# A change to a kernel

A Trainium2 kernel in raw Bass. Each change is traced through the code before it is run; then its result is given, and at the end why.

## The inputs

From the reference program:

~~~python
kernel_name = 'mk_prb_d1_jaxref_r8_b42707'
_drawn_inputs = setup_inputs
def setup_inputs(seed: int=0):
    np.random.seed(seed)
    _w = jnp.asarray
    def _L0_attn_setup():
        import jax, jax.numpy as jnp
        import numpy as np
        B, T, D, R = (4, 256, 128, 32)
        key = jax.random.key(seed)
        kx, ku = jax.random.split(key)
        x = jax.random.normal(kx, (B, T, D), dtype=jnp.float32)
        U = jax.random.normal(ku, (D, R), dtype=jnp.float32) * 0.05
        return {'x': x, 'U': U}
    _L0_attn_in = _L0_attn_setup()
    def _L0_ffn_setup():
        import jax, jax.numpy as jnp
        import numpy as np
        B, S, H = (4, 256, 128)
        E, K = (8, 2)
        I_R, I_S = (4 * H, 8 * H)
        CAP_FACTOR = 1.25
        SCALE = 1.0
        key = jax.random.key(seed)
        ks = jax.random.split(key, 9)
        std = 0.02
        return {'x': jax.random.normal(ks[0], (B, S, H), jnp.float32), 'router_w': std * jax.random.normal(ks[1], (E, H), jnp.float32), 'rg': std * jax.random.normal(ks[2], (E, H, I_R), jnp.float32), 'ru': std * jax.random.normal(ks[3], (E, H, I_R), jnp.float32), 'rd': std * jax.random.normal(ks[4], (E, I_R, H), jnp.float32), 'sg': std * jax.random.normal(ks[5], (H, I_S), jnp.float32), 'su': std * jax.random.normal(ks[6], (H, I_S), jnp.float32), 'sd': std * jax.random.normal(ks[7], (I_S, H), jnp.float32)}
    _L0_ffn_in = _L0_ffn_setup()
    _d = {'L0_attn_x': _L0_attn_in['x'], 'L0_attn_U': _L0_attn_in['U'], 'L0_ffn_router_w': _L0_ffn_in['router_w'], 'L0_ffn_rg': _L0_ffn_in['rg'], 'L0_ffn_ru': _L0_ffn_in['ru'], 'L0_ffn_rd': _L0_ffn_in['rd'], 'L0_ffn_sg': _L0_ffn_in['sg'], 'L0_ffn_su': _L0_ffn_in['su'], 'L0_ffn_sd': _L0_ffn_in['sd']}
    _x0 = _d['L0_attn_x']
    _d['L0_attn_x'] = jax.random.normal(jax.random.fold_in(jax.random.key(seed), 1), (4, 512, 128), dtype=_x0.dtype)
    del _x0
    return _d
def setup_inputs(seed=0):
    import zlib
    import numpy as np
    out = dict(_drawn_inputs(seed))
    spreads = {}
    factors = {'L0_attn_U': 8.0,
     'L0_ffn_router_w': 8.0,
     'L0_ffn_rg': 8.0,
     'L0_ffn_ru': 8.0,
     'L0_ffn_rd': 8.0,
     'L0_ffn_sg': 6.802,
     'L0_ffn_su': 6.762,
     'L0_ffn_sd': 6.765}
    for name, (base, spread) in spreads.items():
        noise = np.random.default_rng([zlib.crc32(name.encode()), seed]).standard_normal(out[name].shape)
        drawn = base * np.exp(spread * noise) if base else spread * noise
        out[name] = jnp.asarray(drawn.astype(out[name].dtype))
    for name, factor in factors.items():
        out[name] = (out[name] * factor).astype(out[name].dtype)
    return out
~~~

## The kernel

This version passes the check below. Parts that the changes do not touch are left out, as marked.

~~~python
from contextlib import ExitStack
import concourse.bass as bass
from concourse import mybir
ALU = mybir.AluOpType
ACT = mybir.ActivationFunctionType
AX_X = mybir.AxisListType.X
F32 = mybir.dt.float32
F32R = mybir.dt.float32r
BF16 = mybir.dt.bfloat16
I32 = mybir.dt.int32
P = 128
LN_EPS = 1e-5
RMS_EPS = 1.1920928955078125e-07
CAP_FACTOR = 1.25
TOP_K = 2
def moe_attention_kernel(nc, x_in, U_in, rw_in, rg_in, ru_in, rd_in, sg_in, su_in, sd_in, out):
    B, S, D = x_in.shape
    R = U_in.shape[1]
    E, _, IR = rg_in.shape
    IS = sg_in.shape[1]
    assert D == P and S == 512 and R == 32 and TOP_K == 2
    T = B * S
    NT = T // P
    TG = S // P
    CAP = max(int(CAP_FACTOR * T / E), 1)
    CR = IR // P
    CS = IS // P
# ... lines 28 to 40 stand in the diff
    ORDER = [("block", b, c) for b in range(EARLY) for c in range(CS)]
    for e in range(E):
        ORDER += [("expert", e, c) for c in range(CR)]
        if e in SPREAD:
            ORDER.append(("block", B - 1, SPREAD.index(e)))
    ORDER += [("block", B - 1, c) for c in range(len(SPREAD), CS)]
    at = {chunk: q for q, chunk in enumerate(ORDER)}
    FIRST = at["block", WIDE[0], 0]
# ... lines 49 to 58 left out
    def closing_chunk(job):
        kind, i = job
        return at[kind, i, (CS if kind == "block" else CR) - 1]
# ... lines 62 to 66 left out
    def width(q):
        return S if ORDER[q][0] == "block" else CAP
# ... lines 69 to 72 left out
    slots_dram = nc.dram_tensor("slots_dram", (E * CAP, RW), F32).ap()
    routed_dram = nc.dram_tensor("routed_dram", (2 * T, D), F32).ap()
# ... lines 75 to 77 left out
    with ExitStack() as ctx:
        def sb(name, shape, dt=F32):
            return ctx.enter_context(nc.sbuf_tensor(name, shape, dt))
        def sem(name):
            return ctx.enter_context(nc.semaphore(name))
# ... lines 83 to 87 left out
        xnT_hi = sb("xnT_hi", [P, T], F32R)
        xnT_lo = sb("xnT_lo", [P, T], F32R)
        ident = sb("ident", [P, P])
# ... lines 91 to 93 left out
        ones_bf = sb("ones_bf", [P, P], BF16)
        ones_f = sb("ones_f", [P, P])
        e_ids = sb("e_ids", [P, E])
        e_ids_i = sb("e_ids_i", [P, E], I32)
# ... lines 98 to 102 left out
        place_i = sb("place_i", [P, NT], I32)
        place = sb("place", [P, 2, NT])
        later = sb("later", [P, NT])
        slot0_i = sb("slot0_i", [P, E, NT], I32)
        slot0 = sb("slot0", [P, E, NT])
        slot_end = sb("slot_end", [P, E, NT])
# ... lines 109 to 111 left out
        fold = sb("fold", [P, B, E])
# ... lines 113 to 148 left out
        sw_hi = sb("sw_hi", [P, 2, IS], F32R)
        sw_lo = sb("sw_lo", [P, 2, IS], F32R)
        sd = sb("sd", [P, CS, D])
# ... lines 152 to 166 left out
        xg = sb("xg", [P, XB, 3, RW])
        xgT_hi = sb("xgT_hi", [P, 2, CAP], F32R)
        xgT_lo = sb("xgT_lo", [P, 2, CAP], F32R)
        silu = sb("silu", [P, 2, S])
        hid_s = sb("hid_s", [P, CS, S])
        hid_hi = sb("hid_hi", [P, PARTS, S], F32R)
        hid_lo = sb("hid_lo", [P, PARTS, S], F32R)
        assert CS == 2 * TG and B % 2 == 0
        assert CS * D + 2 * CR * D <= T
        sd_hi, sd_lo = [t[:, 0:CS * D].rearrange("p (c d) -> p c d", c=CS) for t in (yL, yR)]
        rd_hi, rd_lo = [t[:, CS * D:CS * D + 2 * CR * D].rearrange("p (s c d) -> p s c d", s=2, c=CR)
                        for t in (yL, yR)]
        turned_out = sb("turned_out", [P, S])
        eo = sb("eo", [P, 2, 3, D])
        with ExitStack() as room:
            probs = room.enter_context(nc.sbuf_tensor("probs", [P, 2, TG, S], F32))
            ysq = room.enter_context(nc.sbuf_tensor("ysq", [R, 2, S], F32))
            norm_parts = room.enter_context(nc.sbuf_tensor("norm_parts", [P, S], F32R))
            lgT = room.enter_context(nc.sbuf_tensor("lgT", [P, S], F32))
        with ExitStack() as room:
            ew_more = room.enter_context(nc.sbuf_tensor("ew_more", [P, 2, 2, 2, IR], F32R))
            rd_more = room.enter_context(nc.sbuf_tensor("rd_more", [P, 2, 2, CR, D], F32R))
# ... lines 189 to 203 stand in the diff
        rank_ps = bank[5][:, rank_cols].rearrange("p (e t) -> p e t", e=E)
        tot_ps = bank[5][:, NT * 3 * E:NT * 4 * E]
        x_in_s = [sem(f"x_loaded{g}") for g in range(B)]
        rw_loaded, U_loaded = sem("rw_loaded"), sem("U_loaded")
        sw_loaded = [sem(f"sw_loaded{h}") for h in range(2)]
# ... lines 209 to 212 left out
        xg_padded = sem("xg_padded")
        slots_emptied = sem("slots_emptied")
        scattered = sem("scattered")
        eo_written = [sem(f"eo_written{i}") for i in range(2)]
        routed_loaded = [[sem(f"routed_loaded{k}{g}") for g in range(B)] for k in range(2)]
        row2_copied = sem("row2_copied")
# ... lines 219 to 225 stand in the diff
        dve_const = sem("dve_const")
        dve_step = sem("dve_step")
        ve_ready = sem("ve_ready")
        root_ready = sem("root_ready")
        rstd_ready, nmr_ready = sem("rstd_ready"), sem("nmr_ready")
        xn_ready = sem("xn_ready")
        xn_ready_act = sem("xn_ready_act")
        rwT_zeroed = sem("rwT_zeroed")
        rwT_turned, rwT_hi_s, rwT_ready = sem("rwT_turned"), sem("rwT_hi_s"), sem("rwT_ready")
        U_hi_s, U_ready = sem("U_hi_s"), sem("U_ready")
        xnT_turned, xnT_hi_s, xnT_ready = sem("xnT_turned"), sem("xnT_hi_s"), sem("xnT_ready")
# ... lines 237 to 247 left out
        sw_hi_s, sw_ready = sem("sw_hi_s"), sem("sw_ready")
# ... lines 249 to 251 left out
        gate_done, chunk_done = sem("gate_done"), sem("chunk_done")
        silu_ready, hid_ready = sem("silu_ready"), sem("hid_ready")
# ... lines 254 to 271 left out
        def _(sp):
# ... lines 273 to 278 left out
            def load_slots(e):
                s = e % XB
                rows = slots_dram[e * CAP:(e + 1) * CAP, :]
                sp.dma_start(xg[:, e % XB, 0:2, :], rows[0:2 * P, :].rearrange("(p r) d -> p r d", r=2)
                             ).then_inc(xg_loaded[s], 16)
                sp.dma_start(xg[0:TAIL, e % XB, 2, :], rows[2 * P:CAP, :]).then_inc(xg_loaded[s], 16)
            def load_x(g):
                sp.dma_start(acc[:, TG * g:TG * g + TG, :], x_v[g]).then_inc(x_in_s[g], 16)
# ... lines 287 to 307 left out
            sp.wait_ge(sw_ready, CS // 2)
# ... lines 309 to 320 left out
            def next_slots(e):
                before = e - XB
                sp.wait_ge(eo_written[before % 2], 48 * (before // 2 + 1))
                load_slots(e)
            def load_routed(k):
                for g in range(B):
                    sp.dma_start(routed[:, k, TG * g:TG * g + TG, :].rearrange("p t d -> p (t d)"), routed_v[k, g]
# ... lines 328 to 332 left out
            sp.wait_ge(xg_padded, 1)
# ... lines 334 to 351 left out
            for g in range(B - 1):
                sp.wait_ge(summed, B + g + 1)
                sp.dma_start(out_v[g], acc[:, TG * g:TG * g + TG, :]).then_inc(out_written, 16)
            for h in range(2):
                sp.wait_ge(block_added, B + h)
                sp.dma_start(out_v[B - 1][:, 2 * h:2 * h + 2, :],
                             acc[:, TG * (B - 1) + 2 * h:TG * (B - 1) + 2 * h + 2, :]).then_inc(out_written, 16)
            sp.wait_ge(out_written, 16 * (B + 1))
        @block.gpsimd
        def _(pool):
# ... lines 362 to 366 left out
            G = nc.gpsimd
            G.iota(fill[:, 1:2].bitcast(I32), pattern=[[0, 1]], base=2 * T, channel_multiplier=0
                   ).then_inc(fill_set, 1)
            G.memset(minus_ones[:, :], -1.0)
            after(G.memset(ones_f[:, :], 1.0))
            G.affine_select(out=ident[:, :], in_=ones_f[:, :], compare_op=ALU.is_equal,
                            fill=0.0, base=0, pattern=[[-1, P]], channel_multiplier=1)
            G.affine_select(out=tri[:, :], in_=minus_ones[:, :], compare_op=ALU.is_ge,
# ... lines 375 to 381 stand in the diff
            G.affine_select(out=last_two[:, :], in_=ones_f[:, 0:1], compare_op=ALU.is_ge,
                            fill=0.0, base=-(K0 + 2), pattern=[[0, 1]], channel_multiplier=1)
            after(G.affine_select(out=from_lo[:, :], in_=minus_ones[:, 0:1], compare_op=ALU.is_ge,
                                  fill=0.0, base=-(K0 + 1), pattern=[[0, 1]], channel_multiplier=1))
            G.affine_select(out=minus_lo[:, :], in_=from_lo[:, :], compare_op=ALU.is_ge,
                            fill=0.0, base=K0 + 2, pattern=[[0, 1]], channel_multiplier=-1)
            G.affine_select(out=seg[:, :].rearrange("p (e t) -> p e t", e=E),
# ... lines 389 to 394 stand in the diff
                G.tensor_tensor(sw_lo[:, :, cols], sw_raw[:, :, cols], sw_hi[:, :, cols].bitcast(F32),
                                ALU.subtract).then_inc(sw_ready, 1)
                if i == 1:
                    pool.wait_ge(U_hi_s, 1)
                    for j in range(3):
                        last = G.tensor_tensor(U_lo[:, j, :], U_raw[:, :], U_hi[:, j, :].bitcast(F32), ALU.subtract)
# ... lines 401 to 408 left out
            for t in range(NT):
                for k, row in enumerate((row1, row2)):
                    G.indirect_dma_start(
                        slots_dram, bass.IndirectOffsetOnAxis(slot_i[:, k, t:t + 1], 0), row[:, t, 0:RW], None,
                        bounds_check=E * CAP - 1, oob_is_err=False).then_inc(scattered, 16)
            def split_weights(e):
                pool.wait_ge(ew_hi_s, 2 * (e + 1))
                hi, lo = weights_of(e)
                G.tensor_tensor(lo, ew_raw[:, e % 2, :, :], hi.bitcast(F32), ALU.subtract).then_inc(ew_split_pool, 1)
            def split_down_weights(e):
                pool.wait_ge(rd_hi_s, e + 1)
                hi, lo = down_weights_of(e)
                G.tensor_tensor(lo, rd_raw[:, e % 2, :, :], hi.bitcast(F32), ALU.subtract).then_inc(rd_split_pool, 1)
            def write_routed(e):
                pool.wait_ge(eo_ready, e + 1)
                for r in range(3):
                    n = P if r < 2 else TAIL
                    G.indirect_dma_start(
                        routed_dram, bass.IndirectOffsetOnAxis(xg[0:n, e % XB, r, 1:2].bitcast(I32), 0),
                        eo[0:n, e % 2, r, :], None,
                        bounds_check=2 * T - 1, oob_is_err=False).then_inc(eo_written[e % 2], 16)
# ... lines 430 to 437 left out
        def _(act):
            C = nc.scalar
            def root_of(gs):
                ts = slice(TG * gs[0], TG * (gs[-1] + 1))
                act.wait_ge(ve_ready, pass_of[gs[0]] + 1)
# ... lines 443 to 449 stand in the diff
            def turned_hi(g):
                act.wait_ge(xnT_turned, g + 1)
                C.copy(xnT_hi[:, S * g:S * g + S], turn_b[g % 2][:, :]).then_inc(xnT_hi_s, 1)
            def y_hi(g):
                cols = slice(S * g, S * g + S)
# ... lines 455 to 457 left out
                C.activation(ysq[:, g % 2, :], turn_b[g % 2][0:R, :], ACT.Square).then_inc(ysq_ready, 1)
                C.copy(yL[0:3 * R, cols], turn_b[g % 2][0:3 * R, :])
                C.copy(yR[0:3 * R, cols], turn_b[g % 2][0:3 * R, :]).then_inc(y_hi_s, 1)
            def n_hi(g):
# ... lines 462 to 465 left out
                C.copy(norm_parts[NR, :], turn_b[g % 2][NR, :]).then_inc(nhi_ready, 1)
            def n_left(g):
                act.wait_ge(norm_split, g + 1)
                C.activation(yL[NR, S * g:S * g + S], norm_parts[NR, :].bitcast(F32), ACT.Identity,
                             bias=first_two[NR, 0:1], scale=last_two[NR, 0:1]).then_inc(yL_ready, 1)
            def exps(b):
                for j in range(TG):
                    t = TG * b + j
# ... lines 474 to 476 left out
                    C.activation(probs[:, b % 2, j, :], bank[j][:, :], ACT.Exp, scale=2.0
                                 ).then_inc(prob_ready, 1)
            def silu_chunk(q):
                act.wait_ge(gate_done, q + 1)
# ... lines 481 to 487 stand in the diff
                if w >= PARTS:
                    act.wait_ge(parts_used, w - PARTS + 1)
                C.copy(hid_hi[:, w % PARTS, 0:n], up_bank(q)[:, 0:n]).then_inc(hid_hi_s, 1)
            def copy_out(job):
# ... lines 492 to 494 left out
                C.copy(turned_out[:, 0:width(q)], sums_b[:, 0:width(q)]).then_inc(out_copied, 1)
            def round_weights(e, w):
                if w == 0:
                    act.wait_ge(ew_loaded[e % 2], 32 * (e // 2 + 1))
                    if e >= EW:
                        act.wait_ge(chunk_done, at["expert", e - EW, CR - 1] + 1)
                    elif e >= 3:
                        act.wait_ge(att_done, 2 * B)
                C.copy(weights_of(e)[0][:, w, :], ew_raw[:, e % 2, w, :]).then_inc(ew_hi_s, 1)
            def round_down_weights(e):
# ... lines 505 to 507 left out
                elif e >= 2:
                    act.wait_ge(y_ready, B)
                    act.wait_ge(lg_done, 1)
                C.copy(down_weights_of(e)[0], rd_raw[:, e % 2, :, :]).then_inc(rd_hi_s, 1)
            def slots_hi(e):
                act.wait_ge(xg_turned, e + 1)
                if e >= 2:
                    act.wait_ge(chunk_done, at["expert", e - 2, CR - 1] + 1)
                C.copy(xgT_hi[:, e % 2, :], turn_b[0][:, 0:CAP]).then_inc(xg_hi_s, 1)
            def round_shared(i):
                cols = slice(2 * P * i, 2 * P * (i + 1))
# ... lines 519 to 553 stand in the diff
            silu_chunk(6)
            silu_chunk(7)
            act.wait_ge(e2_asked, 1)
            C.activation(e2[:, :], m2[:, :], ACT.Exp).then_inc(e2_ready, 1)
            n_left(0)
# ... lines 559 to 573 left out
            C.copy(sd_hi, sd[:, :, :]).then_inc(sd_hi_s, 1)
            for q in range(FIRST, len(ORDER)):
                kind, i, c = ORDER[q]
                if job_after(q) is not None:
                    copy_out(job_after(q))
                silu_chunk(q)
                if q - 1 in nth_split:
                    split_hi(q - 1)
                if kind == "block" and i == WIDE[0]:
                    if c == 0:
                        round_down_weights(0)
                    elif c in (1, 2):
                        round_weights(1, c - 1)
                    elif c == 3:
                        round_down_weights(1)
                    elif c in (4, 5):
                        round_weights(2, c - 4)
                    elif c == 6:
                        round_down_weights(2)
                elif kind == "block" and i == EARLY - 1:
                    if c < 2:
                        round_weights(3, c)
                    elif c == 2:
                        round_down_weights(3)
                    elif c in (3, 4):
                        round_weights(4, c - 3)
                    elif c == 6:
                        slots_hi(0)
                elif kind == "expert":
# ... lines 603 to 609 left out
        def _(dve):
# ... lines 611 to 617 left out
            def then(ins):
                mark(ins)
                settle()
            V.memset(fill[:, 0:1], 0.0)
            V.memset(fill[:, 2:RW], 0.0).then_inc(fill_zeroed, 1)
            V.memset(half[:, :], -0.5)
# ... lines 624 to 630 stand in the diff
                    last = V.bn_stats(stats[:, t, :], acc[:, t, :])
                mark(last)
            def variances_of(gs):
                settle()
                ts = slice(TG * gs[0], TG * (gs[-1] + 1))
                for t in range(ts.start, ts.stop):
                    last = V.bn_aggr(mv[:, t, :], stats[:, t, :])
                then(last)
                V.tensor_scalar(ve[:, 0, ts], mv[:, ts, 1], LN_EPS, None, ALU.add)
                V.tensor_scalar(ve[:, 1, ts], mv[:, ts, 1], 1.0 + RMS_EPS, LN_EPS * RMS_EPS, ALU.mult, ALU.add
                                ).then_inc(ve_ready, 1)
            def rstd_of(gs):
                ts = slice(TG * gs[0], TG * (gs[-1] + 1))
                n = pass_of[gs[0]] + 1
                dve.wait_ge(root_ready, n)
                then(V.reciprocal(nw_a[:, :, ts], root[:, :, ts]))
                then(V.tensor_tensor(nw_b[:, :, ts], nw_a[:, :, ts], ve[:, :, ts], ALU.mult))
                then(V.scalar_tensor_tensor(out=nw_c[:, :, ts], in0=nw_b[:, :, ts], scalar=0.25,
                                            in1=root[:, :, ts], op0=ALU.mult, op1=ALU.add))
                V.reciprocal(rstd[:, :, ts], nw_c[:, :, ts]).then_inc(rstd_ready, 1)
                dve.wait_ge(rstd_ready, n)
# ... lines 652 to 658 stand in the diff
            def turned_lo(g):
                cols = slice(S * g, S * g + S)
                dve.wait_ge(xnT_hi_s, g + 1)
                V.tensor_tensor(xnT_lo[:, cols], turn_b[g % 2][:, :], xnT_hi[:, cols].bitcast(F32),
                                ALU.subtract).then_inc(xnT_ready, 1)
            def per_token(ap):
                return ap.rearrange("p (t o) -> p t o", o=1).to_broadcast([P, NT, E])
            ids = e_ids[:, :].rearrange("p (o e) -> p o e", o=1).to_broadcast([P, NT, E])
            def route_logits():
                dve.wait_ge(lg_done, 1)
                then(V.tensor_tensor(z[:, :, :].rearrange("p (g j) e -> p j g e", g=B),
                                     lg_ps.rearrange("p (j g e) -> p j g e", j=TG, g=B),
                                     rms[:, :].rearrange("p (g j o) -> p j g o", g=B, o=1
                                                         ).to_broadcast([P, TG, B, E]), ALU.mult))
                mark(V.tensor_reduce(m1[:, :], z[:, :, :], AX_X, ALU.max))
            def route_best():
                settle()
                then(V.tensor_tensor(z2[:, :, :], z[:, :, :], per_token(m1[:, :]), ALU.subtract))
                then(V.tensor_scalar(z[:, :, :], z2[:, :, :], -87.5, None, ALU.max))
                mark(V.tensor_scalar(z2[:, :, :], z[:, :, :], 0.0, float(E), ALU.is_lt, ALU.mult))
            def route_first():
                settle()
                then(V.tensor_tensor(key[:, :, :], z2[:, :, :], ids, ALU.add))
                then(V.tensor_reduce(i1[:, :], key[:, :, :], AX_X, ALU.min))
                mark(V.tensor_tensor(chosen[:, 0, :, :], ids, per_token(i1[:, :]), ALU.is_equal))
            def route_next():
                settle()
                then(V.scalar_tensor_tensor(out=z2[:, :, :], in0=chosen[:, 0, :, :], scalar=-1000.0, in1=z[:, :, :],
                                            op0=ALU.mult, op1=ALU.add))
# ... lines 688 to 690 left out
            def route_second():
                settle()
                then(V.scalar_tensor_tensor(out=z2[:, :, :], in0=key[:, :, :], scalar=float(E), in1=ids,
                                            op0=ALU.mult, op1=ALU.add))
                mark(V.tensor_reduce(i2[:, :], z2[:, :, :], AX_X, ALU.min))
            def route_chosen():
                settle()
                then(V.tensor_tensor(chosen[:, 1, :, :], ids, per_token(i2[:, :]), ALU.is_equal))
                V.tensor_tensor(sel[:, :, :], chosen[:, 0, :, :], chosen[:, 1, :, :], ALU.add
                                ).then_inc(sel_ready, 1)
            def route_places():
                then(V.tensor_tensor(later[:, :], i1[:, :], i2[:, :], ALU.is_gt))
                V.scalar_tensor_tensor(out=row1[:, :, 1].bitcast(I32), in0=later[:, :], scalar=float(T),
                                       in1=place[:, 0, :], op0=ALU.mult, op1=ALU.add)
                V.scalar_tensor_tensor(out=row2[:, :, 1].bitcast(I32), in0=later[:, :], scalar=-float(T),
                                       in1=place[:, 1, :], op0=ALU.mult, op1=ALU.add).then_inc(places_ready, 1)
            def route_slots():
                flat = lambda a: a.rearrange("p e t -> p (e t)")
                dve.wait_ge(rank_done, 1)
                then(V.tensor_tensor_scan(flat(incl[:, :, :]), seg[:, :], tot_ps, 0.0, ALU.mult, ALU.add))
                V.tensor_tensor(pos[:, :, :], incl[:, :, :], rank_ps, ALU.add).then_inc(pos_ready, 1)
                dve.wait_ge(pos_ready, 1)
                then(V.tensor_tensor(over[:, :, :], pos[:, :, :], slot_end[:, :, :], ALU.is_ge))
                then(V.scalar_tensor_tensor(out=flat(slot[:, :, :]), in0=flat(over[:, :, :]),
                                            scalar=float(2 * NO_SLOT), in1=flat(pos[:, :, :]),
                                            op0=ALU.mult, op1=ALU.add))
# ... lines 717 to 736 left out
            def n_lo(g):
                dve.wait_ge(nhi_ready, g + 1)
                V.scalar_tensor_tensor(out=norm_parts[NR, :], in0=norm_parts[NR, :].bitcast(F32),
                                       scalar=minus_lo[NR, 0:1], in1=turn_b[g % 2][NR, :],
                                       op0=ALU.mult, op1=ALU.add).then_inc(norm_split, 1)
                dve.wait_ge(norm_split, g + 1)
                V.tensor_scalar(yR[NR, S * g:S * g + S], norm_parts[NR, :].bitcast(F32),
                                first_two[NR, 0:1], last_two[NR, 0:1], ALU.mult, ALU.add).then_inc(y_ready, 1)
            def add_attention(b, h):
                dve.wait_ge(att_done, 2 * b + h + 1)
                o = down_b[h][:, 0:2 * (D + 1)].rearrange("p (r c) -> p r c", r=2)
                t = TG * b + 2 * h
                then(V.reciprocal(rden[:, t:t + 2], o[:, :, D]))
                for r in range(2):
                    last = V.scalar_tensor_tensor(out=acc[:, t + r, :], in0=o[:, r, 0:D],
                                                  scalar=rden[:, t + r:t + r + 1], in1=acc[:, t + r, :],
                                                  op0=ALU.mult, op1=ALU.add)
                last.then_inc(att_added, 1)
            def mult_chunk(q):
                kind, i, c = ORDER[q]
                n, up = width(q), up_bank(q)
                dve.wait_ge(silu_ready, q + 1)
                dve.wait_ge(chunk_done, q + 1)
                hid = up[:, 0:n] if q in nth_split else hid_s[:, c, :]
                V.tensor_tensor(hid, up[:, 0:n], silu[:, q % 2, 0:n], ALU.mult).then_inc(hid_ready, 1)
            def split_lo(q):
                w, n = nth_split[q], width(q)
                dve.wait_ge(hid_hi_s, w + 1)
                V.tensor_tensor(hid_lo[:, w % PARTS, 0:n], up_bank(q)[:, 0:n],
# ... lines 766 to 775 left out
            def slots_lo(e):
                dve.wait_ge(xg_hi_s, e + 1)
                V.tensor_tensor(xgT_lo[:, e % 2, :], turn_b[0][:, 0:CAP],
                                xgT_hi[:, e % 2, :].bitcast(F32), ALU.subtract).then_inc(xg_ready, 1)
            def block_sum(b):
# ... lines 781 to 783 left out
                else:
                    dve.wait_ge(turned, JOBS.index(("block", b)) + 1)
                    dve.wait_ge(att_added, 2 * (b + 1))
                    source = turn_b[1]
                a = acc[:, TG * b:TG * b + TG, :].rearrange("p t d -> p (t d)")
                V.tensor_tensor(a, source[:, :], a, ALU.add).then_inc(block_added, 1)
            def expert_out(e):
# ... lines 791 to 793 left out
                V.tensor_tensor(eo[:, e % 2, :, :], turn_b[1][:, 0:3 * D].rearrange("p (r d) -> p r d", r=3),
                                xg[:, e % XB, :, 0:1].to_broadcast([P, 3, D]), ALU.mult).then_inc(eo_ready, 1)
            def end_block_sum(h):
                dve.wait_ge(end_down, h + 1)
                t = TG * (B - 1) + 2 * h
                a = acc[:, t:t + 2, :].rearrange("p t d -> p (t d)")
                V.tensor_tensor(a, (turn_b[0], sums_b)[h][:, 0:2 * D], a, ALU.add).then_inc(block_added, 1)
            def add_routed(k, g):
                if g < B - 1:
                    dve.wait_ge(block_added, g + 1)
                dve.wait_ge(routed_loaded[k][g], 16)
                ts = slice(TG * g, TG * g + TG)
# ... lines 806 to 852 stand in the diff
            route_chosen()
            route_places()
            mult_chunk(6)
            mult_chunk(7)
# ... lines 857 to 876 left out
            for q in range(FIRST, len(ORDER)):
# ... lines 878 to 880 left out
                mult_chunk(q)
                if q - 1 in nth_split:
                    split_lo(q - 1)
                if job_after(q) is not None:
# ... lines 885 to 889 left out
                if kind == "block" and i == WIDE[0]:
                    if c < 2:
                        split_weights(0, c)
                    elif c == 2:
                        split_down_weights(0)
                    elif c in (3, 4):
                        split_weights(1, c - 3)
                    elif c == 5:
# ... lines 898 to 900 left out
                elif kind == "block" and i == EARLY - 1:
                    if c == 0:
                        split_down_weights(2)
                    elif c in (1, 2):
                        split_weights(3, c - 1)
                    elif c == 3:
                        split_down_weights(3)
                    elif c in (4, 5):
                        split_weights(4, c - 4)
                    elif c == 6:
                        slots_lo(0)
                elif kind == "expert" and c == 1 and i + 1 < E:
# ... lines 913 to 922 left out
        def _(pe):
            M = nc.tensor.matmul
            def parts(o, w_hi, w_lo, m_hi, m_lo):
                M(o, w_hi, m_hi, start=True, stop=False)
                M(o, w_hi, m_lo, start=False, stop=False)
                return M(o, w_lo, m_hi, start=False, stop=True)
            def warm(n):
                with pe.Fori(0, n, 5):
                    for _ in range(5):
                        M(turn_b[1][:, 0:P], ones_bf[:, :], ones_bf[:, :], start=True, stop=True)
# ... lines 933 to 939 stand in the diff
                                               ident[:, :])
# ... lines 941 to 952 stand in the diff
                last.then_inc(lg_done, 1)
            def project(g):
                cols = slice(S * g, S * g + S)
                if g < 2:
                    pe.wait_ge(xnT_ready, B + g - 1)
                else:
                    pe.wait_ge(y_ready, g - 1)
                parts(turn_b[g % 2][0:3 * R, :], U_hi[:, :, :].rearrange("p j r -> p (j r)"),
                      U_lo[:, :, :].rearrange("p j r -> p (j r)"), xnT_hi[:, cols], xnT_lo[:, cols]
                      ).then_inc(y_done, 1)
            def norms(g):
                pe.wait_ge(ysq_ready, g + 1)
                M(turn_b[g % 2][NR, :], half[:, :], ysq[:, g % 2, :], start=True, stop=True
                  ).then_inc(n_done, 1)
            def scores(b):
                pe.wait_ge(y_ready, b + 1)
# ... lines 969 to 975 stand in the diff
                      yR[0:3 * R + 4, S * b:S * b + S], start=True, stop=True).then_inc(score_done, 1)
            def attend(b, h):
                pe.wait_ge(prob_ready, TG * (b + 1))
                if b >= 1:
                    pe.wait_ge(att_added, 2 * (b - 1) + h + 1)
                elif h == 0:
# ... lines 982 to 984 left out
                for i in range(2 * h, 2 * h + 2):
                    for j in range(TG):
                        last = M(down_b[h][:, (D + 1) * (i % 2):(D + 1) * (i % 2 + 1)],
                                 probs[:, b % 2, j, P * i:P * i + P], xn_ones[:, TG * b + j, :],
                                 start=(j == 0), stop=(j == TG - 1))
                last.then_inc(att_done, 1)
            def ranks():
                pe.wait_ge(sel_ready, 1)
                s = sel[:, :, :].rearrange("p t e -> p e t")
# ... lines 994 to 1007 stand in the diff
                    pe.wait_ge(att_added, 2 * B - 1)
                elif q - 3 in nth_split:
                    pe.wait_ge(hid_split, nth_split[q - 3] + 1)
# ... lines 1011 to 1023 stand in the diff
                             start=(c == 0), stop=(c == CS - 1))
                return last
            def down_first_block(tiles):
                if 0 in tiles:
                    pe.wait_ge(lgT_copied, 1)
                    pe.wait_ge(sd_loaded, 16)
                    pe.wait_ge(hid_ready, CS)
                for i in tiles:
                    last = down_tile(down_b[0][:, D * i:D * i + D], i)
                if TG - 1 in tiles:
                    last.then_inc(first_down, 1)
            def down_end_block():
                b = B - 1
                first, second = turn_b[0], sums_b
                pe.wait_ge(xg_ready, E)
                pe.wait_ge(hid_ready, at["block", b, CS - 2])
                down_tile(first[:, 0:D], 0, range(CS - 2))
                pe.wait_ge(out_copied, len(JOBS))
                down_tile(second[:, 0:D], 2, range(CS - 2))
                pe.wait_ge(hid_ready, at["block", b, CS - 1] + 1)
                down_tile(first[:, 0:D], 0, range(CS - 2, CS))
                down_tile(first[:, D:2 * D], 1).then_inc(end_down, 1)
                down_tile(second[:, 0:D], 2, range(CS - 2, CS))
                down_tile(second[:, D:2 * D], 3).then_inc(end_down, 1)
            def down_chunk(q):
# ... lines 1049 to 1051 left out
                if kind == "block":
                    w_hi, w_lo, close = sd_hi[:, c, :], sd_lo[:, c, :], c == CS - 1
                    pe.wait_ge(sd_split, 1)
                else:
                    hi, lo = down_weights_of(i)
                    w_hi, w_lo, close = hi[:, c, :], lo[:, c, :], c == CR - 1
# ... lines 1058 to 1060 left out
                elif c == 0:
                    pe.wait_ge(out_copied, job)
                pe.wait_ge(hid_split, w + 1)
                M(sums_b[:, 0:n], w_hi, hid_hi[:, w % PARTS, 0:n], start=(c == 0), stop=False)
                M(sums_b[:, 0:n], w_hi, hid_lo[:, w % PARTS, 0:n], start=False, stop=False)
                M(sums_b[:, 0:n], w_lo, hid_hi[:, w % PARTS, 0:n], start=False, stop=close).then_inc(parts_used, 1)
            def turn_out(job):
# ... lines 1068 to 1076 left out
                for i in range(TG if JOBS[job][0] == "block" else 3):
                    last = nc.tensor.transpose(turn_b[1][:, P * i:P * i + P],
                                               turned_out[:, P * i:P * i + P], ident[:, :])
                last.then_inc(turned, 1)
            def turn_slots(e):
# ... lines 1082 to 1086 left out
                for r in range(3):
                    last = nc.tensor.transpose(turn_b[0][:, P * r:P * r + P], xg[:, e % XB, r, 2:RW], ident[:, :])
                last.then_inc(xg_turned, 1)
            def up_of_expert(e, c):
# ... lines 1091 to 1093 left out
                up_chunk(at["expert", e, c], lambda m: hi[:, m, P * c:P * c + P],
                         lambda m: lo[:, m, P * c:P * c + P], xgT_hi[:, e % 2, :], xgT_lo[:, e % 2, :])
            pe.wait_ge(ones_set, 1)
            warm(WARMING)
            pe.wait_ge(consts, 1)
# ... lines 1099 to 1125 stand in the diff
            down_first_block(range(0, TG - 1))
            project(2)
            scores(0)
            down_first_block(range(TG - 1, TG))
            norms(2)
# ... lines 1131 to 1138 left out
            for q in range(FIRST, len(ORDER)):
                kind, i, c = ORDER[q]
                if kind == "block":
                    up_of_block(i, c)
# ... lines 1143 to 1146 left out
                if job_after(q) is not None:
# ... lines 1148 to 1150 left out
                elif kind == "expert" and c == 0 and i + 1 < E:
# ... lines 1152 to 1174 left out
~~~

## The check

Each version is built for the chip and then run in the instruction-level simulator with its race detector on. The run must end, and the outputs must be finite and agree with the reference within bounds. A version can fail by a data race, a semaphore race, a deadlock, NaN or inf, wrong values, a read of memory that it has not written, or a refusal by the build. The simulator fills memory that was never written with NaN and refuses most reads of bytes that still belong to an earlier tile. The race detector takes semaphore waits and drains, with what follows from them, as order. Queue order serves between TensorE's matmuls and transposes, except in the row-tile case below; on another engine it does not order a compute instruction's write after an earlier compute instruction's read, whatever the distance. It also counts as data races, when nothing orders them, two engines on one PSUM bank and 32-partition quadrant, reads included; two matmuls from different row tiles of one tiling mode into one bank and quadrant; and two Pool instructions in which different Q7 cores both read or both write the same 16 partitions, the cores being counted from each operand's start partition. A wait on an engine's compute instruction covers its earlier compute instructions. Most reads of SBUF or PSUM bytes last written under another tensor's name are refused, padding included.

## Change 1, to the kernel above

~~~diff
--- before.py
+++ after.py
@@ -28,13 +28,14 @@
     NO_SLOT = E * CAP
     TAIL = CAP - 2 * P
     assert 0 < TAIL <= P and E <= 8
-    PASSES = [(0,), (1,), (2, 3)]
+    PASSES = [(0,), (1, 2, 3)]
     pass_of = [i for i, gs in enumerate(PASSES) for _ in gs]
     assert len(pass_of) == B
     WARMING = 60
     EARLY = B - 1
     RW = D + 2
     XB = 5
+    ON_DVE = [TG // 2] + [TG - 1] * (B - 1)
     WIDE = range(1, EARLY)
     NR = slice(3 * R, 3 * R + 4)
     SPREAD = ()
@@ -189,15 +190,19 @@
         with ExitStack() as room:
             routed = room.enter_context(nc.sbuf_tensor("routed", [P, 2, NT, D], F32))
         bank = [ctx.enter_context(nc.psum_tensor(f"bank{i}", [P, 512], F32)) for i in range(8)]
-        gate_b = [bank[0], bank[2]]
-        up_b = [bank[1], bank[3]]
+        gate_b = [bank[0], bank[2], bank[4]]
+        up_b = [bank[1], bank[3], bank[5]]
         up_ring = [bank[1], bank[3], bank[4]]
         down_b = [bank[4], bank[5]]
         sums_b = bank[5]
         turn_b = [bank[6], bank[7]]
+        def bank_set(q):
+            return q if q < 3 else (q - 3) % 2 if q < FIRST else (q - FIRST) % 2
+        def gate_bank(q):
+            return gate_b[bank_set(q)]
         def up_bank(q):
-            return up_b[q % 2] if q < FIRST else up_ring[(q - FIRST) % 3]
-        rw_ps = bank[4][:, 64:64 + E]
+            return up_b[bank_set(q)] if q < FIRST else up_ring[(q - FIRST) % 3]
+        rw_ps = turn_b[1][:, 2 * P:2 * P + E]
         assert 4 * E == P // B
         lg_ps = bank[5][:, 0:NT * E]
         rank_cols = slice(NT * 2 * E, NT * 3 * E)
@@ -219,7 +224,7 @@
         routed_zeroed = sem("routed_zeroed")
         out_written = sem("out_written")
         pool_step = sem("pool_step")
-        consts = sem("consts")
+        ids_set, consts = sem("ids_set"), sem("consts")
         fill_set, fill_zeroed = sem("fill_set"), sem("fill_zeroed")
         ones_set = sem("ones_set")
         wgt_ready = sem("wgt_ready")
@@ -375,7 +380,7 @@
                             fill=0.0, base=0, pattern=[[-1, P]], channel_multiplier=1)
             G.iota(place_i[:, :], pattern=[[1, NT]], base=0, channel_multiplier=NT)
             G.iota(slot0_i[:, :, :], pattern=[[CAP, E], [0, NT]], base=0, channel_multiplier=0)
-            G.iota(e_ids_i[:, :], pattern=[[1, E]], base=0, channel_multiplier=0)
+            G.iota(e_ids_i[:, :], pattern=[[1, E]], base=0, channel_multiplier=0).then_inc(ids_set, 1)
             K0 = 3 * R
             G.affine_select(out=first_two[:, :], in_=ones_f[:, 0:1], compare_op=ALU.is_ge,
                             fill=0.0, base=K0 + 1, pattern=[[0, 1]], channel_multiplier=-1)
@@ -389,6 +394,9 @@
                             in_=ones_f[:, 0:E * NT].rearrange("p (e t) -> p e t", e=E),
                             compare_op=ALU.is_gt, fill=0.0, base=0,
                             pattern=[[0, E], [1, NT]], channel_multiplier=0).then_inc(consts, 1)
+            pool.wait_ge(consts, 1)
+            G.memset(xg[TAIL:P, :, 2, :], 0.0).then_inc(xg_padded, 1)
+            pool.wait_ge(xg_padded, 1)
             for i in range(CS // 2):
                 cols = slice(2 * P * i, 2 * P * (i + 1))
                 pool.wait_ge(sw_hi_s, i + 1)
@@ -443,7 +451,7 @@
                 C.activation(root[:, :, ts], ve[:, :, ts], ACT.Sqrt, scale=0.25).then_inc(root_ready, 1)
             def normalize(g):
                 act.wait_ge(nmr_ready, pass_of[g] + 1)
-                for t in range(TG * g + TG // 2, TG * g + TG):
+                for t in range(TG * g + ON_DVE[g], TG * g + TG):
                     last = C.activation(xn[:, t, :], acc[:, t, :], ACT.Identity, bias=nmr[:, t:t + 1],
                                         scale=rstd[:, 0, t:t + 1])
                 last.then_inc(xn_ready_act, 1)
@@ -481,7 +489,7 @@
                 if q >= 2:
                     act.wait_ge(hid_ready, q - 1)
                 n = width(q)
-                C.activation(silu[:, q % 2, 0:n], gate_b[q % 2][:, 0:n], ACT.Silu).then_inc(silu_ready, 1)
+                C.activation(silu[:, q % 2, 0:n], gate_bank(q)[:, 0:n], ACT.Silu).then_inc(silu_ready, 1)
             def split_hi(q):
                 w, n = nth_split[q], width(q)
                 act.wait_ge(hid_ready, q + 1)
@@ -519,35 +527,34 @@
                 act.wait_ge(sw_loaded[2 * i * P // (IS // 2)], 32)
                 C.copy(sw_hi[:, :, cols], sw_raw[:, :, cols]).then_inc(sw_hi_s, 1)
             root_of(PASSES[0])
+            normalize(0)
             round_shared(0)
-            normalize(0)
-            root_of(PASSES[1])
             turned_hi(0)
-            normalize(1)
             act.wait_ge(rwT_turned, 1)
             act.wait_ge(rwT_zeroed, 1)
             C.copy(rwT[:, B - 1, 0:E], rw_ps).then_inc(rwT_hi_s, 1)
             round_shared(1)
-            turned_hi(1)
-            root_of(PASSES[2])
-            silu_chunk(0)
-            normalize(2)
-            normalize(3)
-            silu_chunk(1)
             act.wait_ge(U_loaded, 16)
             for j in range(3):
                 last = C.copy(U_hi[:, j, :], U_raw[:, :])
             last.then_inc(U_hi_s, 1)
+            root_of(PASSES[1])
+            silu_chunk(0)
+            normalize(1)
+            silu_chunk(1)
+            normalize(2)
+            turned_hi(1)
+            normalize(3)
             turned_hi(2)
+            silu_chunk(2)
             turned_hi(3)
-            silu_chunk(2)
+            silu_chunk(3)
             round_shared(2)
-            silu_chunk(3)
+            silu_chunk(4)
             act.wait_ge(lgT_done, B)
             C.copy(lgT[:, :], bank[4][:, :]).then_inc(lgT_copied, 1)
             round_shared(3)
             y_hi(0)
-            silu_chunk(4)
             y_hi(1)
             silu_chunk(5)
             n_hi(0)
@@ -624,7 +631,15 @@
             V.memset(rwT[:, :, :].bitcast(F32), 0.0).then_inc(rwT_zeroed, 1)
             V.memset(ones_bf[:, :], 1.0).then_inc(ones_set, 1)
             V.memset(row1[:, :, RW:RW + 1], 1.0)
-            V.memset(xg[TAIL:P, :, 2, :], 0.0).then_inc(xg_padded, 1)
+            dve.wait_ge(ids_set, 1)
+            V.tensor_copy(e_ids[:, :], e_ids_i[:, :])
+            V.tensor_copy(place[:, 0, :], place_i[:, :])
+            then(V.tensor_copy(slot0[:, :, :], slot0_i[:, :, :]))
+            V.tensor_scalar(place[:, 1, :], place[:, 0, :], float(T), None, ALU.add)
+            V.tensor_scalar(slot_end[:, :, :], slot0[:, :, :], float(CAP), None, ALU.add)
+            by_row = ident[:, :].rearrange("p (g i e) -> p g i e", g=B, e=E)
+            V.tensor_tensor(fold[:, :, :], by_row[:, :, 0, :], by_row[:, :, 1, :], ALU.add
+                            ).then_inc(dve_const, 1)
             def stats_of(g):
                 dve.wait_ge(x_in_s[g], 16)
                 for t in range(TG * g, TG * g + TG):
@@ -652,7 +667,7 @@
                 V.scalar_tensor_tensor(out=nmr[:, ts], in0=mv[:, ts, 0], scalar=-1.0, in1=rstd[:, 0, ts],
                                        op0=ALU.mult, op1=ALU.mult).then_inc(nmr_ready, 1)
             def normalize(g):
-                for t in range(TG * g, TG * g + TG // 2):
+                for t in range(TG * g, TG * g + ON_DVE[g]):
                     last = V.tensor_scalar(xn[:, t, :], acc[:, t, :], mv[:, t, 0:1], rstd[:, 0, t:t + 1],
                                            ALU.subtract, ALU.mult)
                 last.then_inc(xn_ready, 1)
@@ -806,47 +821,36 @@
                 V.tensor_tensor(acc[:, ts, :], routed[:, k, ts, :], acc[:, ts, :], ALU.add).then_inc(summed, 1)
             stats_of(0)
             variances_of(PASSES[0])
-            stats_of(1)
             rstd_of(PASSES[0])
             normalize(0)
-            variances_of(PASSES[1])
+            stats_of(1)
+            turned_lo(0)
             stats_of(2)
-            rstd_of(PASSES[1])
-            turned_lo(0)
-            normalize(1)
-            stats_of(3)
             dve.wait_ge(rwT_hi_s, 1)
             V.tensor_tensor(rwT[:, B - 1, E:2 * E], rw_ps, rwT[:, B - 1, 0:E].bitcast(F32), ALU.subtract
                             ).then_inc(rwT_ready, 1)
-            variances_of(PASSES[2])
-            dve.wait_ge(consts, 1)
-            V.tensor_copy(e_ids[:, :], e_ids_i[:, :])
-            then(V.tensor_copy(place[:, 0, :], place_i[:, :]))
-            V.tensor_scalar(place[:, 1, :], place[:, 0, :], float(T), None, ALU.add)
-            then(V.tensor_copy(slot0[:, :, :], slot0_i[:, :, :]))
-            V.tensor_scalar(slot_end[:, :, :], slot0[:, :, :], float(CAP), None, ALU.add)
-            by_row = ident[:, :].rearrange("p (g i e) -> p g i e", g=B, e=E)
-            V.tensor_tensor(fold[:, :, :], by_row[:, :, 0, :], by_row[:, :, 1, :], ALU.add
-                            ).then_inc(dve_const, 1)
+            stats_of(3)
+            variances_of(PASSES[1])
+            rstd_of(PASSES[1])
+            normalize(1)
+            mult_chunk(0)
+            normalize(2)
+            mult_chunk(1)
+            normalize(3)
             turned_lo(1)
-            rstd_of(PASSES[2])
-            normalize(2)
-            mult_chunk(0)
-            normalize(3)
+            turned_lo(2)
+            mult_chunk(2)
             dve.wait_ge(rstd_ready, len(PASSES))
             mark(V.tensor_tensor(std[:, :], ve[:, 0, :], rstd[:, 0, :], ALU.mult))
-            mult_chunk(1)
+            turned_lo(3)
             settle()
             mark(V.tensor_tensor(rms[:, :], std[:, :], rstd[:, 1, :], ALU.mult))
-            turned_lo(2)
-            turned_lo(3)
-            mult_chunk(2)
             mult_chunk(3)
+            mult_chunk(4)
             settle()
             route_logits()
             route_best()
             route_first()
-            mult_chunk(4)
             route_next()
             route_second()
             mult_chunk(5)
@@ -933,7 +937,9 @@
             def turn(g):
                 pe.wait_ge(xn_ready, g + 1)
                 pe.wait_ge(xn_ready_act, g + 1)
-                if g >= 2:
+                if g == 1:
+                    pe.wait_ge(rwT_ready, 1)
+                elif g >= 2:
                     pe.wait_ge(xnT_ready, g - 1)
                 for j in range(TG):
                     last = nc.tensor.transpose(turn_b[g % 2][:, P * j:P * j + P], xn[:, TG * g + j, :],
@@ -941,12 +947,14 @@
                 last.then_inc(xnT_turned, 1)
             def logits(g):
                 pe.wait_ge(xnT_ready, g + 1)
+                pe.wait_ge(silu_ready, 3)
                 cols = slice(S * g, S * g + S)
                 w = rwT[:, B - 1 - g:2 * B - 1 - g, :].rearrange("p b c -> p (b c)")
                 M(bank[4][:, :], w, xnT_hi[:, cols], start=(g == 0), stop=False)
                 M(bank[4][:, :], w, xnT_lo[:, cols], start=False, stop=(g == B - 1)).then_inc(lgT_done, 1)
             def fold_logits():
                 pe.wait_ge(lgT_copied, 1)
+                pe.wait_ge(hid_ready, 3)
                 for j in range(TG):
                     last = M(lg_ps[:, B * E * j:B * E * (j + 1)], lgT[:, P * j:P * j + P],
                              fold[:, :, :].rearrange("p g e -> p (g e)"), start=True, stop=True)
@@ -969,7 +977,7 @@
                 pe.wait_ge(yL_ready, b + 1)
                 for j in range(TG):
                     if b == 0:
-                        pe.wait_ge(hid_ready, CS - 1 + j // 2)
+                        pe.wait_ge(hid_ready, CS)
                     else:
                         pe.wait_ge(prob_ready, TG * (b - 1) + j + 1)
                     M(bank[j][:, :], yL[0:3 * R + 4, S * b + P * j:S * b + P * j + P],
@@ -994,14 +1002,17 @@
                 M(rank_ps, tri[:, :], s, start=True, stop=False)
                 M(rank_ps, ones_f[0:1, :], slot0[0:1, :, :], start=False, stop=True)
                 M(tot_ps.rearrange("p (e t) -> p e t", e=E), ones_bf[:, :], s, start=True, stop=True).then_inc(rank_done, 1)
-            def up_chunk(q, w_hi, w_lo, m_hi, m_lo):
+            def up_chunk(q, w_hi, w_lo, m_hi, m_lo, between=None):
                 n, up = width(q), up_bank(q)
-                if q >= 2:
-                    pe.wait_ge(silu_ready, q - 1)
-                parts(gate_b[q % 2][:, 0:n], w_hi(0), w_lo(0), m_hi, m_lo).then_inc(gate_done, 1)
+                before = q - 3 if q < 5 else q - 2
+                if q >= 3:
+                    pe.wait_ge(silu_ready, before + 1)
+                parts(gate_bank(q)[:, 0:n], w_hi(0), w_lo(0), m_hi, m_lo).then_inc(gate_done, 1)
+                if between is not None:
+                    turn(between)
                 if q < FIRST:
-                    if q >= 2:
-                        pe.wait_ge(hid_ready, q - 1)
+                    if q >= 3:
+                        pe.wait_ge(hid_ready, before + 1)
                 elif q < FIRST + 2:
                     pe.wait_ge(hid_ready, FIRST)
                 elif q == FIRST + 2:
@@ -1011,13 +1022,27 @@
                 else:
                     pe.wait_ge(hid_ready, q - 2)
                 parts(up[:, 0:n], w_hi(1), w_lo(1), m_hi, m_lo).then_inc(chunk_done, 1)
-            def up_of_block(b, c):
+            def first_chunk():
+                w_hi, w_lo = sw_hi[:, :, 0:P], sw_lo[:, :, 0:P]
+                m_hi, m_lo = xnT_hi[:, 0:S], xnT_lo[:, 0:S]
+                gate, up = gate_bank(0)[:, :], up_bank(0)[:, :]
+                pe.wait_ge(sw_hi_s, 1)
+                pe.wait_ge(xnT_hi_s, 1)
+                M(gate, w_hi[:, 0, :], m_hi, start=True, stop=False)
+                M(up, w_hi[:, 1, :], m_hi, start=True, stop=False)
+                pe.wait_ge(xnT_ready, 1)
+                M(gate, w_hi[:, 0, :], m_lo, start=False, stop=False)
+                M(up, w_hi[:, 1, :], m_lo, start=False, stop=False)
+                pe.wait_ge(sw_ready, 1)
+                M(gate, w_lo[:, 0, :], m_hi, start=False, stop=True).then_inc(gate_done, 1)
+                M(up, w_lo[:, 1, :], m_hi, start=False, stop=True).then_inc(chunk_done, 1)
+            def up_of_block(b, c, between=None):
                 pe.wait_ge(xnT_ready, b + 1)
                 if b == 0:
                     pe.wait_ge(sw_ready, c // 2 + 1)
                 up_chunk(at["block", b, c], lambda m: sw_hi[:, m, P * c:P * c + P],
                          lambda m: sw_lo[:, m, P * c:P * c + P],
-                         xnT_hi[:, S * b:S * b + S], xnT_lo[:, S * b:S * b + S])
+                         xnT_hi[:, S * b:S * b + S], xnT_lo[:, S * b:S * b + S], between)
             def down_tile(o, i, cs=range(CS)):
                 for c in cs:
                     last = M(o, hid_s[:, c, P * i:P * i + P], sd[:, c, :],
@@ -1099,27 +1124,24 @@
             turn(0)
             pe.wait_ge(rw_loaded, 16)
             nc.tensor.transpose(rw_ps, rw_raw[:, :], ident[0:E, 0:E]).then_inc(rwT_turned, 1)
-            warm(WARMING // 2)
-            up_of_block(0, 0)
-            turn(1)
+            warm(10)
+            first_chunk()
             up_of_block(0, 1)
+            up_of_block(0, 2)
+            up_of_block(0, 3, between=1)
+            up_of_block(0, 4, between=2)
+            turn(3)
             pe.wait_ge(rwT_ready, 1)
-            logits(0)
-            logits(1)
-            up_of_block(0, 2)
-            turn(2)
-            turn(3)
-            up_of_block(0, 3)
-            logits(2)
-            logits(3)
+            for g in range(B):
+                logits(g)
             pe.wait_ge(U_ready, 1)
             project(0)
             pe.wait_ge(dve_const, 1)
             fold_logits()
             project(1)
-            up_of_block(0, 4)
+            up_of_block(0, 5)
             norms(0)
-            for c in range(5, CS):
+            for c in range(6, CS):
                 up_of_block(0, c)
             ranks()
             norms(1)
~~~

### Trace

1. The diff, hunk by hunk.
 - `PASSES` becomes `[(0,), (1, 2, 3)]`, and `ON_DVE` is `[2, 3, 3, 3]`.
 - Gate and up banks get three sets (0/1, 2/3, 4/5), chosen by `bank_set`. `rw_ps` moves from bank 4 to bank 7, columns 256:264.
 - A new semaphore `ids_set` is raised by Pool's `e_ids_i` iota.
 - The `xg` padding memset moves from DVE to Pool, between waits on `consts` and `xg_padded`.
 - ACT `normalize` and `silu_chunk` use the new split and bank, and ACT's opening sequence is reordered.
 - The DVE constants move early, behind `ids_set`, and DVE's opening sequence is reordered.
 - PE: `turn(1)` waits for `rwT_ready`. `logits` waits for `silu_ready` 3, `fold_logits` for `hid_ready` 3, and `scores(0)` for `hid_ready` 8.
 - PE: `up_chunk` gains `between` and new distances, `first_chunk` is new, and the opening sequence is reordered with `warm(10)`.

2. Shapes. T = 2048, CS = 8, B = 4, CAP = int(1.25·2048/8) = 320, TAIL = 64, FIRST = at["block", 1, 0] = 8. The passes are 0, 1, 1, 1, so `rstd_ready` ends at 2 = `len(PASSES)`. `normalize` splits tokens 2/2 for block 0 and 3/1 for the others; neither loop is empty, so `last` is defined in both.

3. DVE constants without `consts`. Do `place_i`, `slot0_i` and `ident` exist by then? They are issued on Pool before the `e_ids_i` iota, and a wait on that instruction covers the earlier ones. `place[:, 1, :]` and `slot_end` follow the `then` on `slot0`, whose settle also covers the earlier copies. This closes.

4. The Pool memset writes `xg[64:128, :, 2, :]` with cores counted from partition 64, so core 0 writes partitions that core 4 writes in its neighbours. `pool.wait_ge(consts, 1)` stands before it and `pool.wait_ge(xg_padded, 1)` after it, which orders both neighbours. SP waits for `xg_padded` before its slot loads, so the transposes of `xg` follow through the loads.

5. Bank reuse. Sets for q = 0..8 are 0, 1, 2, 0, 1, 0, 1, 0, 0. For q = 3, `before` = 0 and PE waits `silu_ready` 1 and `hid_ready` 1. For q = 4, `before` = 1, and q1 held set 1. For q = 5, `before` = 3, and q3 held set 0. For q = 7, `before` = 5.
 Is q8's gate, in bank 0 after q7 also in bank 0, protected? Its own wait covers only `silu_ready` 7. But `scores(0)` earlier on PE waits `hid_ready` 8, which follows silu(7). The reuse closes as to q7.

6. Banks 4 and 5 after chunk 2. `logits` writes bank 4 after `silu_ready` 3, and `fold_logits` writes bank 5 after `hid_ready` 3. Both readers of chunk 2 are done by then.

7. Bank 7. PE issues the transpose into `rw_ps` with `.then_inc(rwT_turned, 1)`, and then `warm(10)`: two trips of five `M(turn_b[1][:, 0:P], ...)`. `turn_b[1]` is bank 7, the same bank and quadrants as `rw_ps`. ACT waits for `rwT_turned` and runs `C.copy(rwT[:, B - 1, 0:E], rw_ps)`. Does anything order that read against the warm matmuls? `warm` has no wait, and `rwT_turned` covers only the transpose in front of it. Nothing printed orders them. The columns are disjoint, but the Trainium skill's PSUM page states that two engines on one bank and quadrant collide even on disjoint columns. In time, ACT first has normalize(0), round_shared(0) and turned_hi(0) to do, so the ten short matmuls may have ended; as order, the pair is open.

8. Progress of the opening, PE first. `first_chunk` needs `sw_hi_s` 1, `xnT_hi_s` 1, `xnT_ready` 1 and `sw_ready` 1. ACT does normalize(0), round_shared(0), turned_hi(0); DVE does turned_lo(0); Pool splits i = 0. All arrive. Chunk 1 needs `sw_ready` 1//2 + 1 = 1. Chunk 2 needs 2, from ACT's `round_shared(1)`, issued before `root_of(PASSES[1])`. It arrives.

9. Chunk 3, `between=1`: `sw_ready` 2 and `silu_ready` 1 are met. `turn(1)` needs `xn_ready` 2 and `xn_ready_act` 2 (ACT normalize(1), after silu 0) and `rwT_ready`. All arrive. Its up half needs `hid_ready` 1, from DVE's `mult_chunk(0)` after normalize(1). It arrives.

10. Chunk 4, `between=2`. `up_of_block(0, 4, between=2)` begins with `pe.wait_ge(sw_ready, c // 2 + 1)`, that is `sw_ready` ≥ 3. The only printed increment of `sw_ready` is Pool's, one per trip, and trip i = 2 waits for `pool.wait_ge(sw_hi_s, 3)`. The third `sw_hi_s` comes from ACT's `round_shared(2)`.
 Can ACT reach it? After `silu_chunk(1)` ACT runs normalize(2), turned_hi(1), normalize(3), then `turned_hi(2)`, which waits `xnT_turned` ≥ 3. Only after that come silu 2, turned_hi(3), silu 3 and `round_shared(2)`.

11. Who raises `xnT_turned` to 3? `turn(2)`, whose last transpose carries `.then_inc(xnT_turned, 1)`. Its only call is `turn(between)` inside `up_chunk` for chunk 4, after the gate matmuls, themselves after PE's wait on `sw_ready` 3. So PE waits on Pool, Pool on ACT's `round_shared(2)`, ACT on PE's `turn(2)`.
 Could `xnT_turned` already be 3? turn(0) and turn(1) give 2. Could `sw_ready` be 3? Trips i = 0 and 1 give 2, and SP's final `sp.wait_ge(sw_ready, CS // 2)` = 4 agrees with one per trip. The ring is closed on every schedule, since each queue issues in order.

12. The rest: DVE stops at `turned_lo(2)`, waiting `xnT_hi_s` 3, as part of the same stall. No other engine can break the ring.

13. Weighing. Two faults were found: an unordered bank 7 pair (warm against the `rw_ps` copy), which may not overlap in time, and a three-engine cycle PE → Pool → ACT → PE at chunk 4, which is certain. The race could be reported ahead of the stall if the detector speaks at once, but the cycle stops every run. The forecast is that the run never ends.

Verdict before the run: it deadlocks (chance of passing: 2 in 100).

### Result

The version failed with a data race.

~~~text
PsumBankConflict: PSUM bank conflict (core 0): Activation READ(bank7) and the earlier PE WRITE(bank7) both use PSUM bank 7, partitions 0-31, and nothing orders them: the earlier instruction is PE instruction #75 and engine Activation is only synchronized with PE instructions through #65.
Prior Instruction I-1589 :  PE Matmult out=[dt.float32@bank7_set:[[512, 128], [1, 128]]] in=[dt.bfloat16@ones_bf_set:[[128, 128], [1, 128]], dt.bfloat16@ones_bf_set:[[128, 128], [1, 128]]] start_tensor_calc=True stop_tensor_calc=True tile_size=(128, 128) tile_position=(0, 0) 
Current Instruction I-393 : ACT TensorCopy wait:S[rwT_zeroed]>=1 out=[dt.float32r@rwT_set+96:[[224, 128], [1, 8]]] in=[dt.float32@bank7_set+256:[[512, 128], [1, 8]]]  update:S[rwT_hi_s]++1
~~~

## Trying a fix

Step 7 found it: PE #75 is the tenth matmul of `warm(10)`, ACT's wait reaches #65, the `rw_ps` transpose. The warm matmuls must precede that transpose. Steps 10 and 11 hold too, so `round_shared(2)` must precede `turned_hi(2)`.

~~~diff
--- before.py
+++ after.py
@@ -546,9 +546,9 @@
             turned_hi(1)
             normalize(3)
+            round_shared(2)
             turned_hi(2)
             silu_chunk(2)
             turned_hi(3)
             silu_chunk(3)
-            round_shared(2)
             silu_chunk(4)
             act.wait_ge(lgT_done, B)
@@ -1123,7 +1123,7 @@
             pe.wait_ge(consts, 1)
             turn(0)
+            warm(10)
             pe.wait_ge(rw_loaded, 16)
             nc.tensor.transpose(rw_ps, rw_raw[:, :], ident[0:E, 0:E]).then_inc(rwT_turned, 1)
-            warm(10)
             first_chunk()
             up_of_block(0, 1)
~~~

With `warm(10)` ahead, `rwT_turned` covers all ten matmuls, and the next write to bank 7, `turn(1)`, waits for `rwT_ready`. `round_shared(2)` now needs only `sw_loaded[1]` and ACT's earlier work, so Pool can raise `sw_ready` to 3 and chunk 4 can issue `turn(2)`. Semaphore totals stay the same. The remaining risk is a left-out wait before the second half of the shared weights loads, or a further race behind the first; both look unlikely. Chance of passing: 86 in 100.

The patched version passed the check.

The run confirms that the two moves together pass; neither was run alone, so the ring is not proven by a run, and the patched version was not run on a chip. The patch cures both orders at their source. It gives up the filler between the `rw_ps` transpose and `first_chunk`. The text before the patch says "must precede" twice, which is too strict. On the printed lines, a wait on `rwT_ready` before `warm(10)` would also order the pair, and `turn(2)` and `turn(3)` both ahead of chunk 4's `sw_ready` wait would also open the ring. `turn(2)` alone would not, since ACT's `turned_hi(3)`, which needs `turn(3)`, also stands before the old `round_shared(2)`. Neither way was run.

## Why change 1 failed

The rule is the check's: two engines on one PSUM bank and 32-partition quadrant, reads included, must be ordered. A semaphore raised by a compute instruction covers that instruction and the earlier compute instructions on its engine, never those issued behind it.

Before the change the warm matmuls also followed the transpose, but `rw_ps` lay in bank 4, away from their writes.

A run on the chip could go wrong too: the Trainium skill's PSUM page says the hardware neither arbitrates nor stalls on a TensorE write against a ScalarE read of one bank and quadrant at the same time, and raises `PSUM_COLLISION`, and that colliding reads mostly return wrong data. Whether the two overlap in time was not run.

The trace in hindsight. Step 7 found the real pair, and step 13 ranked it wrongly. Step 7 rightly ended on "as order, the pair is open"; step 13 let "may not overlap in time" weigh, but the check counts waits, not time.

Which comes first was also printed. `turn(1)`, called inside chunk 3, waits for `rwT_ready`; DVE raises that after `rwT_hi_s`, which ACT's copy raises. Chunk 4, where the ring closes, comes later on PE. The copy therefore always precedes the stall, so the check meets the race first. Step 13's "the cycle stops every run" and its forecast that the run never ends were false for this check, and so was the verdict of a deadlock.

The ring of steps 10 and 11 holds on the printed lines, but the failing run stopped at the race and did not show it. The patched version does not have it, since its `round_shared(2)` stands before `turned_hi(2)`.

To carry over. When a change moves a PSUM view to another bank, list every access that another engine makes to the same bank and quadrants, reads and filler matmuls included, and find the wait that orders it against each use of the view; for the check an open pair counts as certain however short the accesses. With two faults, follow the waits to see which must be reached first.
